# A change to a kernel

A Trainium2 kernel in Tile for eight cores. Each change is traced through the code before it is run; then its result is given, and at the end why.

## The inputs

From the reference program:

~~~python
kernel_name = 'mk_vit_tower_d1_tok_img256_2c0ea5'
~~~

The reference program's inputs, by name, type and shape, before any split over the cores:

~~~text
x: bfloat16 [4, 64, 512, 64]
L0_tok_W: bfloat16 [256, 1152]
L0_attn_W_qkv: bfloat16 [256, 768]
L0_attn_b_qkv: bfloat16 [768]
L0_attn_W_out: bfloat16 [256, 256]
L0_attn_b_out: bfloat16 [256]
L0_ffn_router_w: bfloat16 [8, 256]
L0_ffn_w1: bfloat16 [8, 256, 256]
L0_ffn_b1: bfloat16 [8, 256]
L0_ffn_w2: bfloat16 [8, 256, 256]
L0_ffn_b2: bfloat16 [8, 256]
~~~

## The kernel

This version passes the check below.

~~~python
from contextlib import ExitStack
import ml_dtypes
import numpy as np
import concourse.bass as bass
import concourse.tile as tile
from concourse import mybir
from concourse.libnrt import PhysicalAddress, logical_to_physical_core_id
from concourse.replica_groups import get_dma_mask_from_physical
BF = mybir.dt.bfloat16
F32 = mybir.dt.float32
ACT = mybir.ActivationFunctionType
ALU = mybir.AluOpType
AX = mybir.AxisListType
PS = bass.MemoryType.PSUM
GROUPS = [list(range(8))]
SHIFT = 1.0 / 16.0
ROWS = [
    (("R", 0), ("R", 8)), (("R", 2), ("R", 6)), (("R", 4), ("I", 4)), (("I", 2), ("I", 6)),
    (("R", 1), ("R", 7)), (("R", 3), ("R", 5)), (("I", 1), ("I", 7)), (("I", 3), ("I", 5)),
]
def _bf16(v):
    u = np.asarray(v, np.float32).view(np.uint32)
    r = (u + 0x7FFF + ((u >> 16) & 1)) & np.uint32(0xFFFF0000)
    return r.view(np.float32)
def _coef(kind, f, p):
    a = 2.0 * np.pi * ((f * p) % 16) / 16.0
    c = np.cos(a) if kind == "R" else -np.sin(a)
    return 0.0 if abs(c) < 1e-9 else c
def _dft_tables():
    scales = []
    for j in range(8):
        vals = sorted({abs(_coef(k, f, j)) for pr in ROWS for (k, f) in pr} - {0.0})
        s = np.linspace(1.0, 2.0, 20001)
        err = np.zeros_like(s)
        for v in vals:
            err = np.maximum(err, np.abs(_bf16((s * v).astype(np.float32)) / (s * v) - 1))
        scales.append(float(s[int(np.argmin(err))]))
    tab = np.zeros((8, 8, 2), np.float32)
    for j in range(8):
        for kt, pr in enumerate(ROWS):
            for h, (kind, f) in enumerate(pr):
                tab[j, kt, h] = _bf16(np.float32(scales[j] * _coef(kind, f, j)))
    return tab, scales
def _peer(arm, rank):
    node = arm.node_id_4
    logical = arm.logical - arm.logical % 8 + rank
    phys = logical_to_physical_core_id(logical, node, trn_type="TRN2")
    pa = PhysicalAddress.from_phys(phys, node_id=node)
    return pa, get_dma_mask_from_physical(arm.pa.phys, phys)
def _route(arm, src, dst):
    base, node = arm.logical - arm.logical % 8, arm.node_id_4
    a, b = (logical_to_physical_core_id(base + r, node, trn_type="TRN2") for r in (src, dst))
    return get_dma_mask_from_physical(a, b)
def input_shard_spec():
    return {"x": (("core_a", "core_b"), None, None, "hbm")}
def kernel(tc, ins, outs):
    nc = tc.nc
    x = ins["x"]
    out = outs[0]
    V, A, T, G, S = nc.vector, nc.scalar, nc.tensor, nc.gpsimd, nc.sync
    pid = nc.sync.partition_id()
    pid_sa = nc.partition_id(engines=(mybir.EngineType.SP, mybir.EngineType.Activation))
    tab, scales = _dft_tables()
    cst = np.zeros((128, 128 + 64 + 64 + 4), np.float32)
    cst[:, 0:128] = np.eye(128)
    cst[:, 128:192] = np.concatenate([np.eye(64), np.eye(64)], 0)
    for j in range(8):
        for kt in range(8):
            col = 192 + (j // 2) * 16 + kt * 2 + j % 2
            sign = -1.0 if kt >= 4 and j % 2 else 1.0
            cst[0:64, col] = sign * tab[j, kt, 0]
            cst[64:128, col] = sign * tab[j, kt, 1]
    for p in range(36):
        cst[p, 256 + p % 4] = 1.0
    cst_d = nc.inline_tensor(cst.astype(ml_dtypes.bfloat16), name="dftconst")
    mts = np.zeros((4, 128, 16, 64), np.float32)
    for jp in range(4):
        for p in range(128):
            mts[jp, p, :, p % 64] = cst[p, 192 + 16 * jp:192 + 16 * jp + 16]
    mts_d = nc.inline_tensor(mts.reshape(512, 1024).astype(ml_dtypes.bfloat16), name="dftmats")
    with ExitStack() as st:
        const = st.enter_context(tc.tile_pool(name="const", bufs=1))
        big = st.enter_context(tc.tile_pool(name="big", bufs=1))
        small = st.enter_context(tc.tile_pool(name="small", bufs=6))
        dram = st.enter_context(tc.tile_pool(name="dram", bufs=2, space=bass.MemoryType.DRAM))
        hA = big.tile([128, 16, 256], F32, name="hA")
        lnT = big.tile([128, 2, 2048], BF, name="lnT")
        q2T = big.tile([128, 2, 2048], BF, name="q2T")
        w1 = big.tile([128, 8, 2, 256], BF, name="w1")
        w2 = big.tile([128, 8, 2, 256], BF, name="w2")
        qp = st.enter_context(tc.tile_pool(name="qp", bufs=2))
        xst = ExitStack()
        xp = xst.enter_context(tc.tile_pool(name="xp", bufs=1))
        work = xst.enter_context(tc.tile_pool(name="work", bufs=3))
        cb = const.tile([128, 260], BF, name="cb")
        A.dma_start(out=cb[:], in_=cst_d[:, :])
        ident = cb[:, 0:128]
        Wn = const.tile([128, 2, 1152], BF, name="Wn")
        S.dma_start(out=Wn[:], in_=ins["L0_tok_W"][:, :].rearrange("(h p) f -> p h f", p=128))
        XR = [xp.tile([128, 8, 8, 32], BF, name=f"XR{c}") for c in range(4)]
        XA = xp.tile([128, 8, 32, 32], BF, name="XA")
        XB = xp.tile([128, 8, 32, 32], BF, name="XB")
        xr = x[0].rearrange("c (k q p) v -> q c k p v", k=32, q=2, p=8)
        Wqkv = const.tile([128, 2, 768], BF, name="Wqkv")
        Wo = const.tile([128, 2, 256], BF, name="Wo")
        g1 = const.tile([1, 1], F32, name="g1")
        G.memset(g1[:], 0.0)
        A.activation(g1[:], g1[:], ACT.Gelu)
        Ms = [xp.tile([128, 16, 64], BF, name=f"M{jp}") for jp in range(4)]
        for jp in range(2):
            S.dma_start(out=Ms[jp][:].rearrange("p q c -> p (q c)"), in_=mts_d[128 * jp:128 * jp + 128, :])
        boutb = const.tile([128, 256], BF, name="boutb")
        for ch in range(4):
            ks = slice(8 * ch, 8 * ch + 8)
            (A if ch == 0 else S).dma_start(out=XR[ch][64:128], in_=xr[1, :, ks])
            S.dma_start(out=XR[ch][0:64], in_=xr[0, :, ks])
            if ch == 0:
                for jp in range(2, 4):
                    S.dma_start(out=Ms[jp][:].rearrange("p q c -> p (q c)"), in_=mts_d[128 * jp:128 * jp + 128, :])
                S.dma_start(out=Wqkv[:], in_=ins["L0_attn_W_qkv"][:, :].rearrange("(h p) f -> p h f", p=128))
                S.dma_start(out=boutb[:], in_=ins["L0_attn_b_out"][:].partition_broadcast(128))
                S.dma_start(out=Wo[:], in_=ins["L0_attn_W_out"][:, :].rearrange("(h p) f -> p h f", p=128))
        sm = const.tile([38, 128], BF, name="sm")
        bkrow = const.tile([1, 256], BF, name="bkrow")
        xe = const.tile([64, 32], BF, name="xe")
        b2r = const.tile([128, 256], BF, name="b2r")
        S.dma_start(out=w1[:], in_=ins["L0_ffn_w1"][:, :, :].rearrange("e (h p) f -> p e h f", p=128))
        S.dma_start(out=w2[:], in_=ins["L0_ffn_w2"][:, :, :].rearrange("e (h p) f -> p e h f", p=128))
        bkv = const.tile([128, 256], BF, name="bkv")
        E0 = const.tile([128, 128], BF, name="E0")
        V.memset(E0[:], 0.0)
        V.memset(E0[0:1, :], 1.0 / (256.0 * SHIFT))
        onesn = const.tile([128, 128], BF, name="onesn")
        V.memset(onesn[:], -1.0 / 256.0)
        zero = const.tile([128, 128], BF, name="zero")
        G.memset(zero[:], 0.0)
        mhalf = const.tile([128, 4], F32, name="mhalf")
        G.memset(mhalf[:], -0.5)
        G.memset(bkv[:], 0.0)
        ones = const.tile([128, 128], BF, name="ones")
        V.memset(ones[:], 1.0)
        identf = const.tile([128, 128], F32, name="identf")
        revi = const.tile([128, 4, 8], F32, name="revi")
        scp = const.tile([128, 4], F32, name="scp")
        scm = const.tile([128, 4], F32, name="scm")
        for j in range(8):
            hs = slice(64 * (j % 2), 64 * (j % 2) + 64)
            G.memset(scp[hs, j // 2:j // 2 + 1], 1.0 / (4.0 * scales[j]))
            G.memset(scm[hs, j // 2:j // 2 + 1], -1.0 / (4.0 * scales[j]))
        WX = const.tile([128, 8, 256], BF, name="WX")
        Wqc = const.tile([128, 2, 256], BF, name="Wqc")
        WkA = const.tile([128, 2, 256], BF, name="WkA")
        Wvo = const.tile([128, 2, 256], BF, name="Wvo")
        smv = const.tile([128, 2], BF, name="smv")
        bvo = const.tile([128, 256], F32, name="bvo")
        smT = const.tile([128, 38], BF, name="smT")
        b1f = const.tile([128, 16], F32, name="b1f")
        bq1 = const.tile([128, 2], F32, name="bq1")
        b2z = const.tile([128, 4, 256], BF, name="b2z")
        mskf = const.tile([128, 4], F32, name="mskf")
        kvr = const.tile([128, 516], F32, name="kvr")
        KVP = const.tile([128, 2, 258], F32, name="KVP")
        KVb = const.tile([128, 2, 256], BF, name="KVb")
        invn = const.tile([128, 16], F32, name="invn")
        G.memset(KVP[:, :, 257:258], 0.0)
        def piece_even(ch, i):
            ks = slice(8 * ch, 8 * ch + 8)
            xq = XR[ch][:].rearrange("c k p v -> c p k v")
            d, sl = i % 2, i // 2
            src = d ^ sl
            V.tensor_copy(XA[64 * d:64 * d + 64, sl::2, ks, :], xq[64 * src:64 * src + 64, d::2])
        def piece_odd_first(ch, q):
            i, hf = q // 2, q % 2
            ks = slice(8 * ch, 8 * ch + 8)
            xq = XR[ch][:].rearrange("c k p v -> c p k v")
            sl = slice(i + 4 * hf, i + 4 * hf + 3, 2)
            A.activation(XB[64 * i:64 * i + 64, sl, ks, :], xq[64:128, sl], ACT.Copy)
        def piece_odd_second(ch, q):
            i, hf = q // 2, q % 2
            xq = XR[ch][:].rearrange("c k p v -> c p k v")
            d, lo = 1 - i, 1 if ch == 0 else 0
            dst = XB[64 * d:64 * d + 64, i + 4 * hf:i + 4 * hf + 3:2]
            G.tensor_copy(dst[:, :, 8 * ch + lo - 1:8 * ch + 7, :], xq[0:64, d + 4 * hf:d + 4 * hf + 3:2, lo:8, :])
            if ch == 3:
                G.tensor_copy(dst[:, :, 31, :], xe[:].unsqueeze(1).broadcast_to([64, 2, 32]))
        E = mybir.EngineType
        order = ExitStack()
        order.enter_context(tc.manual_schedule(engines={E.PE, E.Activation, E.DVE, E.Pool}))
        msum = const.tile([128, 2, 2], F32, name="msum")
        bm = const.tile([128, 2], F32, name="bm")
        mj = const.tile([128, 256], BF, name="mjunk")
        bks = const.tile([1, 2], F32, name="bks")
        with tc.tile_pool(name="prep", bufs=1) as prep, \
                tc.tile_pool(name="pps", bufs=1, space=PS) as pps:
            warm = pps.tile([128, 512], F32, name="warm")
            for _ in range(9):
                T.matmul(warm[:], lhsT=E0[:], rhs=ones[:].unsqueeze(1).broadcast_to([128, 4, 128]), start=True, stop=True)
            WT = prep.tile([128, 8, 256], BF, name="WT")
            gidx = {("R", f): f for f in range(9)}
            gidx.update({("I", f): 9 + f for f in range(9)})
            Wg = Wn[:].rearrange("p h (g c) -> p h g c", c=64)
            Wp = prep.tile([128, 8, 2, 2, 64], BF, name="Wp")
            G.dma_start(out=sm[0:16, :], in_=ins["L0_ffn_b1"][:, :].rearrange("e (h p) -> (e h) p", p=128))
            G.dma_start(out=sm[16:22, :], in_=ins["L0_attn_b_qkv"][:].rearrange("(a p) -> a p", p=128))
            G.dma_start(out=sm[22:38, :], in_=ins["L0_ffn_router_w"][:, :].rearrange("e (h p) -> (e h) p", p=128))
            G.dma_start(out=bkrow[:], in_=ins["L0_attn_b_qkv"][256:512].unsqueeze(0))
            G.dma_start(out=xe[:], in_=x[0, :, 511, :])
            for kt, (a, b) in enumerate(ROWS):
                ga, gb = gidx[a], gidx[b]
                V.tensor_copy(Wp[:, kt], Wg[:, :, ga:gb + 1:gb - ga, :])
            for k2 in range(4):
                pt = pps.tile([128, 2, 256], BF, name="pt", bufs=3)
                for i in range(2):
                    for h in range(2):
                        T.transpose(pt[:, i, 128 * h:128 * h + 128],
                                    Wp[:, 2 * k2 + i, h].rearrange("p g c -> p (g c)"), ident)
                if k2 % 2 == 0:
                    A.activation(WT[:, 2 * k2:2 * k2 + 2, :], pt[:], ACT.Copy)
                else:
                    V.tensor_copy(WT[:, 2 * k2:2 * k2 + 2, :], pt[:])
            for q in range(2):
                piece_even(0, q)
            pws = []
            for jp in range(4):
                pw = pps.tile([128, 2, 256], F32, name="pw", bufs=4)
                pws.append(pw)
                for par in range(2):
                    use = [kt for kt in range(4 * par, 4 * par + 4) if np.any(tab[2 * jp:2 * jp + 2, kt])]
                    for i, kt in enumerate(use):
                        T.matmul(pw[:, par, :], lhsT=Ms[jp][:, 2 * kt:2 * kt + 2, :].rearrange("p q c -> p (q c)"),
                                 rhs=WT[:, kt, :], start=i == 0, stop=i == len(use) - 1)
            for q in range(4):
                piece_odd_second(0, q)
            piece_odd_first(0, 0)
            piece_odd_first(0, 1)
            for jp in range(4):
                pw = pws[jp]
                if jp < 2:
                    piece_even(0, 2 + jp)
                Es = prep.tile([128, 256], F32, name="Es", bufs=2)
                A.activation(Es[:], pw[:, 0, :], ACT.Identity, scale=scp[:, jp:jp + 1])
                if jp < 2:
                    piece_odd_first(0, 2 + jp)
                if jp == 3:
                    A.activation(mj[0:1, :], bkrow[:], ACT.Copy, scale=1.0 / 256.0, accum_out=bks[:, 0:1])
                    continue
                for sl, sc in enumerate((scp, scm)):
                    V.scalar_tensor_tensor(WX[:, 2 * jp + sl, :], pw[:, 1, :], sc[:, jp:jp + 1], Es[:], ALU.mult, ALU.add)
            for sl, sc in enumerate((scp, scm)):
                V.scalar_tensor_tensor(WX[:, 6 + sl, :], pws[3][:, 1, :], sc[:, 3:4], Es[:], ALU.mult, ALU.add)
            for h in range(2):
                A.activation(mj[:], Wqkv[:, h, 256:512], ACT.Copy, scale=1.0 / 256.0, accum_out=msum[:, h, 1:2])
                V.tensor_scalar(WkA[:, h, :], Wqkv[:, h, 256:512], msum[:, h, 1:2], None, ALU.subtract)
            V.tensor_scalar(bkv[0:1, :], bkrow[:], bks[:, 0:1], None, ALU.subtract)
        kvst = ExitStack()
        kcc = kvst.enter_context(tc.collective(replica_groups=GROUPS, shared_outs=[kvr[:]], sems=1, stream="kv"))
        q4 = {}
        def q_mm(g, c, pq):
            ts = slice(512 * g, 512 * g + 512)
            for h in range(2):
                T.matmul(pq[:], lhsT=Wqc[:, h, 128 * c:128 * c + 128], rhs=lnT[:, h, ts],
                         start=h == 0, stop=h == 1)
        def q_sq(g, c, pq):
            A.activation(q2T[:, c, 512 * g:512 * g + 512], pq[:], ACT.Square, bias=bq1[:, c:c + 1], scale=1024.0)
        def q_4(g, c):
            ts = slice(512 * g, 512 * g + 512)
            q4[g, c] = qp.tile([128, 512], BF, name=f"q4{c}")
            V.tensor_tensor(q4[g, c][:], q2T[:, c, ts], q2T[:, c, ts], ALU.mult)
        def q_sum(g, pn):
            for tt in range(4):
                for c in range(2):
                    T.matmul(pn[:, tt:tt + 1], lhsT=q4[g, c][:, 128 * tt:128 * tt + 128],
                             rhs=ones[:, 0:1], start=c == 0, stop=c == 1)
        qs = {}
        def q_max(g, pn):
            qs[g] = small.tile([128, 4], F32, name="qs")
            V.tensor_scalar(qs[g][:], pn[:, 0:4], (1e-19 * 2.0 ** 20) ** 2, None, ALU.max)
        def q_pow(g):
            G.tensor_tensor(invn[:, 4 * g:4 * g + 4], qs[g][:], mhalf[:], ALU.pow)
        with tc.tile_pool(name="s1ps", bufs=1, space=PS, reuse_waits="tile") as sp:
            psG = [sp.tile([128, 512], F32, name=f"psG{c}") for c in range(2)]
            PH = [sp.tile([128, 512], F32, name=f"PH{i}") for i in range(3)]
            PT = sp.tile([128, 4, 128], BF, name="PT")
            PK = [sp.tile([128, 512], F32, name=f"PK{i}") for i in range(2)]
            mv, lnh, nmr, rstd, k2, k2s, k2p = {}, {}, {}, {}, {}, {}, {}
            def p_trans(t):
                for h in range(2):
                    T.transpose(PT[:, h, :], lnh[t][:, 128 * h:128 * h + 128], ident)
            def p_tok(t, lo=0, hi=8):
                j, o = t // 2, t % 2
                Xs = XA if o == 0 else XB
                for p in range(lo, hi):
                    T.matmul(PH[t % 3][:, 0:256], lhsT=Xs[:, p, 4 * j:4 * j + 4, :], rhs=WX[:, p, :],
                             start=p == 0, stop=p == 7)
            def p_keys(t):
                pk, ts = PK[t % 2], slice(128 * t, 128 * t + 128)
                for h in range(2):
                    T.matmul(pk[:, 0:256], lhsT=lnT[:, h, ts], rhs=WkA[:, h, :], start=h == 0, stop=h == 1)
            def p_gram(t):
                for c in range(2):
                    if t == 0:
                        T.matmul(psG[c][:, 0:384], lhsT=zero[:], rhs=ones[:].unsqueeze(1).broadcast_to([128, 3, 128]),
                                 start=True, stop=False, skip_group_check=True)
                    cs = slice(128 * c, 128 * c + 128)
                    T.matmul(psG[c][:, 0:256], lhsT=lnh[t][:, cs], rhs=k2p[t][:],
                             start=False, stop=t == 15, skip_group_check=True)
                    T.matmul(psG[c][:, 256:384], lhsT=k2p[t][:, cs], rhs=k2p[t][:, cs],
                             start=False, stop=t == 15, skip_group_check=True)
            def a_lnT(t):
                A.activation(lnT[:, :, 128 * t:128 * t + 128], PT[:, 0:2, :], ACT.Copy)
            def a_norm(t):
                lnh[t] = work.tile([128, 256], BF, name="lnh", bufs=5)
                A.activation(lnh[t][:], PH[t % 3][:, 0:256], ACT.Identity, bias=nmr[t][:], scale=rstd[t][:])
            def a_square(t):
                k2[t] = work.tile([128, 256], F32, name="k2")
                k2s[t] = small.tile([128, 1], F32, name="k2s")
                A.activation(k2[t][:], PK[t % 2][:, 0:256], ACT.Square, accum_out=k2s[t][:])
            def v_stats_k2p(t, u):
                if 0 <= t < 16:
                    st6 = small.tile([128, 6], F32, name="st6")
                    mv[t] = small.tile([128, 2], F32, name="mv")
                    V.bn_stats(st6[:], PH[t % 3][:, 0:256])
                if 0 <= u < 16:
                    rk = small.tile([128, 1], F32, name="rk")
                    V.tensor_scalar(k2s[u][:], k2s[u][:], 1e-7, None, ALU.add)
                if 0 <= t < 16:
                    V.bn_aggr(mv[t][:], st6[:])
                if 0 <= u < 16:
                    V.reciprocal(rk[:], k2s[u][:])
                if 0 <= t < 16:
                    V.tensor_scalar(mv[t][:, 1:2], mv[t][:, 1:2], 1e-5, None, ALU.add)
                    V.tensor_scalar(mv[t][:, 0:1], mv[t][:, 0:1], -1.0, None, ALU.mult)
                if 0 <= u < 16:
                    k2p[u] = work.tile([128, 256], BF, name="k2p")
                    V.tensor_scalar(k2p[u][:], k2[u][:], rk[:], None, ALU.mult)
            def v_h(t):
                V.tensor_tensor(hA[:, t, :], PH[t % 3][:, 0:256], boutb[:], ALU.add)
            def g_rstd(t):
                rstd[t] = small.tile([128, 1], F32, name="rstd")
                nmr[t] = small.tile([128, 1], F32, name="nmr")
                G.tensor_tensor(rstd[t][:], mv[t][:, 1:2], mhalf[:, 0:1], ALU.pow)
                G.tensor_scalar(nmr[t][:], mv[t][:, 0:1], rstd[t][:], SHIFT, ALU.mult, ALU.add)
            WvT = work.tile([128, 2, 256], BF, name="WvT", bufs=1)
            def values_weights(i):
                if i == 0:
                    for h in range(2):
                        T.matmul(psG[1][:, 256:512], lhsT=onesn[:], rhs=WkA[:, h, :], start=h == 0, stop=False)
                    T.matmul(psG[1][:, 256:512], lhsT=E0[:], rhs=bkv[:], start=False, stop=True)
                    for h in range(2):
                        V.tensor_tensor(WkA[:, h, :], WkA[:, h, :], psG[1][:, 256:512], ALU.add)
                    for c in range(2):
                        for h in range(2):
                            T.transpose(PT[:, 2 * c + h, :], Wqkv[:, h, 512 + 128 * c:512 + 128 * c + 128], ident)
                    A.activation(WvT[:].rearrange("p c f -> p (c f)"), PT[:].rearrange("p c f -> p (c f)"), ACT.Copy)
                elif i == 1:
                    for h in range(2):
                        for c in range(2):
                            T.matmul(psG[0][:, 256 * h:256 * h + 256], lhsT=WvT[:, c, 128 * h:128 * h + 128], rhs=Wo[:, c, :],
                                     start=c == 0, stop=c == 1)
                    A.activation(Wvo[:], psG[0][:].rearrange("p (h f) -> p h f", h=2), ACT.Copy)
                    T.transpose(PT[:, 0, 0:38], sm[:], cb[0:38, 0:38])
                    A.activation(smT[:], PT[:, 0, 0:38], ACT.Copy)
                    A.activation(smv[:], smT[:, 20:22], ACT.Copy, scale=1.0 / (256.0 * SHIFT))
                else:
                    for c in range(2):
                        T.matmul(psG[1][:, 0:256], lhsT=smv[:, c:c + 1].broadcast_to([128, 128]), rhs=Wo[:, c, :],
                                 start=c == 0, stop=False)
                    for h in range(2):
                        T.matmul(psG[1][:, 0:256], lhsT=onesn[:], rhs=Wvo[:, h, :], start=False, stop=h == 1)
                    T.matmul(psG[1][:, 256:258], lhsT=ones[:], rhs=smT[:, 16:18], start=True, stop=True)
                    A.activation(bvo[:], psG[1][:, 0:256], ACT.Copy)
                    A.activation(bm[:], psG[1][:, 256:258], ACT.Copy, scale=1.0 / 256.0)
                    A.activation(b1f[:], smT[:, 0:16], ACT.Copy)
            def q_shift(ps):
                for c in range(2):
                    for h in range(2):
                        T.matmul(ps[:, c:c + 1], lhsT=Wqc[:, h, 128 * c:128 * c + 128], rhs=ones[:, 0:1], start=h == 0, stop=h == 1)
                V.scalar_tensor_tensor(bq1[:], ps[:, 0:2], -1024.0 * SHIFT, bq1[:], ALU.mult, ALU.add)
            def late_weights(s):
                if s == 11:
                    G.memset(b2r[:], 0.0)
                    G.memset(b2r[32:64, :], 1.0)
                    G.dma_start(out=b2r[0:32, :], in_=ins["L0_ffn_b2"][:, :].unsqueeze(1).broadcast_to([8, 4, 256]))
                    G.tensor_tensor(bm[:, 0:1], bm[:, 0:1], bm[:, 1:2], ALU.add)
                    G.tensor_scalar(bq1[:], smT[:, 16:18], bm[:, 0:1], 1024.0, ALU.subtract, ALU.mult)
                elif s == 12:
                    for h in range(2):
                        A.activation(mj[:], Wqkv[:, h, 0:256], ACT.Copy, scale=1.0 / 256.0, accum_out=msum[:, h, 0:1])
                    for h in range(2):
                        G.tensor_tensor(Wvo[:, h, :], Wvo[:, h, :], bvo[:], ALU.add)
                elif s == 13:
                    for h in range(2):
                        V.tensor_scalar(Wqc[:, h, :], Wqkv[:, h, 0:256], msum[:, h, 0:1], None, ALU.subtract)
                elif s == 14:
                    G.tensor_copy(identf[:], ident)
                    G.tensor_copy(mskf[:], cb[:, 256:260])
                    for e in range(8):
                        G.memset(revi[:, :, e], float(8 - e))
            piece_odd_second(1, 0)
            piece_odd_first(1, 0)
            for s in range(19):
                n1 = s + 1
                t2 = 2 <= s < 18
                if s == 16:
                    q_shift(PK[0])
                if s < 16:
                    p_tok(s, 0, 4)
                if t2:
                    p_trans(s - 2)
                    a_lnT(s - 2)
                if s < 16:
                    p_tok(s, 4, 8)
                else:
                    q_mm((s - 16) // 2 if s < 18 else 1, (s - 16) % 2, PH[(1, 2, 0)[s - 16]])
                if s == 17:
                    q_sq(0, 0, PH[1])
                if 4 <= s < 16:
                    p_gram(s - 4)
                if 1 <= s < 17:
                    a_norm(s - 1)
                if s < 3:
                    values_weights(s)
                if t2:
                    p_keys(s - 2)
                    a_square(s - 2)
                if s == 18:
                    q_sq(0, 1, PH[2])
                    q_sq(1, 0, PH[0])
                if n1 < 12:
                    piece_odd_first(n1 // 4 + 1, n1 % 4)
                v_stats_k2p(s, s - 3)
                if n1 < 12:
                    piece_odd_second(n1 // 4 + 1, n1 % 4)
                if s < 16:
                    g_rstd(s)
                if s == 0:
                    piece_even(1, 0)
                if n1 < 12:
                    piece_even(n1 // 4 + 1, n1 % 4)
                if s < 16:
                    v_h(s)
                if s == 16:
                    p_gram(12)
                if s >= 16:
                    p_gram(s - 3)
                late_weights(s)
                if s == 18:
                    q_4(0, 0)
                    q_4(0, 1)
            junk = [work.tile([128, 128], F32, name=f"junk{c}", bufs=1) for c in range(2)]
            def kv_copy(c):
                A.activation(KVP[:, c, 0:256], psG[c][:, 0:256], ACT.Copy)
            def kv_norm(c):
                V.scalar_tensor_tensor(junk[c][:], psG[c][:, 256:384], 1.0, identf[:], ALU.mult, ALU.mult,
                                       accum_out=KVP[:, c, 256:257])
            kv_copy(0)
            kv_norm(1)
            kv_copy(1)
            kv_norm(0)
            q_sum(0, PK[0])
            q_max(0, PK[0])
            for arm in tc.SwitchCoreId([mybir.EngineType.Pool], n=256):
                pa, mask = _peer(arm, (arm.logical % 8) ^ 1)
                kcc.remote_dma(kvr[:], KVP[:].rearrange("p c f -> p (c f)"), remote_sem=kcc.sems[0],
                               pid=pa.pnc, routing_id=pa.rid, dma_engine_mask=mask)
                kcc.wait_inc(kcc.sems[0], bin(mask).count("1"), acquire=[kvr[:]])
            kvst.close()
            q_mm(1, 1, PH[1])
            q_mm(2, 0, PH[2])
            q_mm(2, 1, PH[0])
            q_sq(1, 1, PH[1])
            q_sq(2, 0, PH[2])
            q_sq(2, 1, PH[0])
            q_4(1, 0)
            q_4(1, 1)
            q_sum(1, PK[1])
            q_max(1, PK[1])
            q_mm(3, 0, PH[1])
            q_mm(3, 1, PH[2])
            q_sq(3, 0, PH[1])
            q_sq(3, 1, PH[2])
            q_4(2, 0)
            q_4(2, 1)
        xst.close()
        late = st.enter_context(tc.tile_pool(name="late", bufs=1))
        stg = late.tile([128, 8, 4096], BF, name="stg")
        xT = lnT
        ov = out[:, :, :].flatten().rearrange("(r v j k x) -> k v r j x", r=8, v=32, j=8, k=4, x=512)
        with tc.tile_pool(name="fps", bufs=1, space=PS, reuse_waits="tile") as sp, \
                tc.tile_pool(name="ffn", bufs=2) as fp, \
                tc.collective(replica_groups=GROUPS, shared_outs=[stg[:]], sems=12, stream="out") as occ:
            state = {}
            PB = sp.tile([128, 2, 256], F32, name="PB")
            PU = [sp.tile([128, 2, 2, 128], BF, name=f"PU{i}") for i in range(2)]
            rs_, s2_, s1_, mv_, cw_, l2_ = {}, {}, {}, {}, {}, {}
            def n_start(g):
                cw_[g] = fp.tile([128, 128], BF, name="cw")
                G.memset(cw_[g][:], 0.0)
                rs_[g] = small.tile([128, 4], F32, name="rs")
                s2_[g] = small.tile([128, 4], F32, name="s2")
                s1_[g] = small.tile([128, 4], F32, name="s1")
            def n_t2(g, tp, bank):
                for i in range(2):
                    t = 4 * g + 2 * tp + i
                    for c in range(2):
                        T.matmul(bank[:, i, :], lhsT=q2T[:, c, 128 * t:128 * t + 128], rhs=KVb[:, c, :],
                                 start=c == 0, stop=c == 1)
            def n_res(g, tp, bank):
                for i in range(2):
                    t = 4 * g + 2 * tp + i
                    V.scalar_tensor_tensor(hA[:, t, :], bank[:, i, :], invn[:, t:t + 1], hA[:, t, :], ALU.mult, ALU.add)
            def n_var(g, tp):
                mvg = mv_[g, tp] = small.tile([128, 2, 2], F32, name="mvg")
                ps = slice(2 * tp, 2 * tp + 2)
                sts = [small.tile([128, 6], F32, name="st6") for _ in range(2)]
                for i in range(2):
                    V.bn_stats(sts[i][:], hA[:, 4 * g + 2 * tp + i, :])
                for i in range(2):
                    V.bn_aggr(mvg[:, i, :], sts[i][:])
                V.tensor_scalar(rs_[g][:, ps], mvg[:, :, 1], 1e-5, None, ALU.add)
            def n_pow(g, tp):
                ps = slice(2 * tp, 2 * tp + 2)
                G.tensor_tensor(rs_[g][:, ps], rs_[g][:, ps], mhalf[:, 0:2], ALU.pow)
            def n_s2(g, tp):
                ps = slice(2 * tp, 2 * tp + 2)
                V.scalar_tensor_tensor(s2_[g][:, ps], mv_[g, tp][:, :, 0], -1.0, rs_[g][:, ps], ALU.mult, ALU.mult)
            def n_l2(g, tp):
                for i in range(2):
                    tt = 2 * tp + i
                    l2 = l2_[g, tt] = fp.tile([128, 256], BF, name="l2", bufs=4)
                    if g >= 2 or g == 0 and i == 0:
                        A.activation(l2[:], hA[:, 4 * g + tt, :], ACT.Identity, bias=s2_[g][:, tt:tt + 1],
                                     scale=rs_[g][:, tt:tt + 1])
                    else:
                        G.tensor_scalar(l2[:], hA[:, 4 * g + tt, :], rs_[g][:, tt:tt + 1], s2_[g][:, tt:tt + 1],
                                        ALU.mult, ALU.add)
            def n_tr(g, tp):
                for i in range(2):
                    for h in range(2):
                        T.transpose(PU[tp][:, h, i, :], l2_[g, 2 * tp + i][:, 128 * h:128 * h + 128], ident)
            def n_xT(g, tp):
                t0 = 512 * g + 256 * tp
                A.activation(xT[:, :, t0:t0 + 256], PU[tp][:].rearrange("p h t k -> p h (t k)"), ACT.Copy)
            def r_logits(g, bank):
                pL = bank[:, 0, 0:32].rearrange("p (t e) -> p t e", t=4)
                rw = smT[:, 22:38].rearrange("p (e h) -> p h e", h=2)
                for tt in range(4):
                    t = 4 * g + tt
                    for h in range(2):
                        T.matmul(pL[:, tt, :], lhsT=xT[:, h, 128 * t:128 * t + 128], rhs=rw[:, h, :], start=h == 0, stop=h == 1)
            sel_, gap_, th_ = {}, {}, {}
            def r_top(g, bank, between=lambda: None):
                pL = bank[:, 0, 0:32].rearrange("p (t e) -> p t e", t=4)
                L = fp.tile([128, 4, 8], F32, name="L")
                V.tensor_copy(L[:], pL)
                sel, mx = [], []
                for i in range(2):
                    m = small.tile([128, 4], F32, name=f"m{i}")
                    V.tensor_reduce(m[:], L[:], AX.X, ALU.max)
                    eq = fp.tile([128, 4, 8], F32, name=f"eq{i}")
                    V.tensor_tensor(eq[:], L[:], m[:].unsqueeze(2).broadcast_to([128, 4, 8]), ALU.is_equal)
                    if i == 1:
                        gap = gap_[g] = small.tile([128, 4], F32, name="gap")
                        V.tensor_tensor(gap[:], mx[0][:], m[:], ALU.subtract)
                    V.tensor_tensor(eq[:], eq[:], revi[:], ALU.mult)
                    r = small.tile([128, 4], F32, name=f"r{i}")
                    V.tensor_reduce(r[:], eq[:], AX.X, ALU.max)
                    V.tensor_tensor(eq[:], revi[:], r[:].unsqueeze(2).broadcast_to([128, 4, 8]), ALU.is_equal)
                    sel.append(eq)
                    mx.append(m)
                    if i == 0:
                        between()
                        V.scalar_tensor_tensor(L[:], eq[:], -3.0e38, L[:], ALU.mult, ALU.add)
                sel_[g] = sel
                V.tensor_scalar(s1_[g][:], rs_[g][:], 1.0, None, ALU.add)
            def r_tanh(g):
                th_[g] = small.tile([128, 4], F32, name="th")
                A.activation(th_[g][:], gap_[g][:], ACT.Tanh, scale=0.5)
            def r_cw(g):
                cw, sel, th = cw_[g], sel_[g], th_[g]
                wt = [small.tile([128, 4], F32, name=f"wt{i}") for i in range(2)]
                V.tensor_scalar(wt[0][:], th[:], 0.5, 0.5, ALU.mult, ALU.add)
                V.tensor_scalar(wt[1][:], th[:], -0.5, 0.5, ALU.mult, ALU.add)
                for i in range(2):
                    V.tensor_tensor(sel[i][:], sel[i][:], wt[i][:].unsqueeze(2).broadcast_to([128, 4, 8]), ALU.mult)
                V.tensor_tensor(cw[:, 0:32].rearrange("p (e t) -> p t e", t=4), sel[0][:], sel[1][:], ALU.add)
                V.tensor_copy(cw[:, 32:36], s2_[g][:])
            def r_cT(g):
                pc = PU[0][:, 0, 0, :]
                T.transpose(pc, cw_[g][:], ident)
                cT = fp.tile([128, 128], BF, name="cT")
                V.tensor_copy(cT[:], pc)
                cd = dram.tile([32, 128], BF, name="cd")
                G.dma_start(out=cd[:, :], in_=cT[0:32, :])
                state[g] = (cT, cd, s1_[g])
            def r_cB(g):
                cT, cd, s1 = state[g]
                cB = fp.tile([128, 8, 512], BF, name="cB")
                G.dma_start(out=cB[:].rearrange("p e t -> p (e t)"),
                            in_=cd[:, :].rearrange("a b -> (a b)").partition_broadcast(128))
                state[g] = (cT, cB, s1)
            def prelim(g):
                n_start(g)
                for tp in range(2):
                    n_t2(g, tp, PB)
                    n_res(g, tp, PB)
                    n_var(g, tp)
                    n_pow(g, tp)
                    n_s2(g, tp)
                    n_l2(g, tp)
                    yield
                for tp in range(2):
                    n_tr(g, tp)
                    n_xT(g, tp)
                    yield
                r_logits(g, PB)
                r_top(g, PB)
                r_tanh(g)
                r_cw(g)
                r_cT(g)
                r_cB(g)
                yield
            hTs = {}
            NH = 14
            def up(g, e, half=None):
                lo, n = (0, 512) if half is None else (256 * half, 256)
                ts = slice(512 * g + lo, 512 * g + lo + n)
                if (g, e) not in hTs:
                    hTs[g, e] = fp.tile([128, 2, 512], BF, name="hT", bufs=NH)
                hT = hTs[g, e]
                for m in range(2):
                    pg = sp.tile([128, 512], F32, name="pg", bufs=3)
                    for h in range(2):
                        T.matmul(pg[:, 0:n], lhsT=w1[:, e, h, 128 * m:128 * m + 128], rhs=xT[:, h, ts], start=h == 0, stop=h == 1)
                    A.activation(hT[:, m, lo:lo + n], pg[:, 0:n], ACT.Gelu, bias=b1f[:, 2 * e + m:2 * e + m + 1])
            def scale(g, e, half=None):
                ts = slice(0, 512) if half is None else slice(256 * half, 256 * half + 256)
                n = ts.stop - ts.start
                hT = hTs[g, e][:, :, ts]
                V.tensor_tensor(hT, hT, state[g][1][:, e, ts].unsqueeze(1).broadcast_to([128, 2, n]), ALU.mult)
            def down(g, tts):
                cT, _, s1 = state[g]
                acc = sp.tile([128, 2, 256], F32, name="acc", bufs=2)
                T.matmul(acc[:, 0:len(tts), :], lhsT=cT[:], rhs=b2z[:, tts[0]:tts[-1] + 1, :],
                         start=True, stop=False, skip_group_check=True)
                for i, tt in enumerate(tts):
                    for e in range(8):
                        for m in range(2):
                            T.matmul(acc[:, i, :], lhsT=hTs[g, e][:, m, 128 * tt:128 * tt + 128], rhs=w2[:, e, m, :],
                                     start=False, stop=e == 7 and m == 1, skip_group_check=True)
                    if i == len(tts) - 1:
                        for k, t2 in enumerate(tts):
                            V.scalar_tensor_tensor(stg[:, 0, 1024 * g + 256 * t2:1024 * g + 256 * t2 + 256], hA[:, 4 * g + t2, :],
                                                   s1[:, t2:t2 + 1], acc[:, k, :], ALU.mult, ALU.add)
                        chunk(g, 256 * tts[0], 256 * len(tts))
                    yield
            n_sent = iter(range(12))
            def chunk(g, lo, n):
                i = next(n_sent)
                sl = slice(1024 * g + lo, 1024 * g + lo + n)
                for arm in tc.SwitchCoreId([mybir.EngineType.Pool], n=256):
                    rank = arm.logical % 8
                    if rank:
                        pa, mask = _peer(arm, 0)
                        occ.remote_dma(stg[:, rank, sl], stg[:, 0, sl], remote_sem=occ.sems[i],
                                       pid=pa.pnc, routing_id=pa.rid, dma_engine_mask=mask)
                    else:
                        occ.wait_entry_barrier(synchronizes=[stg[:, 1:8, sl]])
                        inc = sum(bin(_route(arm, r, 0)).count("1") for r in range(1, 8))
                        occ.wait_inc(occ.sems[i], inc, acquire=[stg[:, 1:8, sl]])
                last.append((g, lo, n))
                if g < 3:
                    stores()
            last = []
            def stores():
                with tc.If((pid if last[0][0] < 3 else pid_sa) == 0):
                    for g, lo, n in last:
                        for k in range(4):
                            eng = A if g == 3 and k >= 2 else S
                            eng.dma_start(out=ov[k, :, :, 2 * g + lo // 512, lo % 512:lo % 512 + n],
                                          in_=stg[32 * k:32 * k + 32, :, 1024 * g + lo:1024 * g + lo + n])
                last.clear()
            def bank():
                return sp.tile([128, 2, 256], F32, name="acc", bufs=2)
            def vals_mm(g, tp, ps):
                for i in range(2):
                    t = 4 * g + 2 * tp + i
                    for h in range(2):
                        T.matmul(ps[:, 256 * i:256 * i + 256], lhsT=lnT[:, h, 128 * t:128 * t + 128], rhs=Wvo[:, h, :],
                                 start=h == 0, stop=h == 1)
            def vals_add(g, tp, ps):
                t = 4 * g + 2 * tp
                V.tensor_tensor(hA[:, t:t + 2, :].rearrange("p t f -> p (t f)"),
                                hA[:, t:t + 2, :].rearrange("p t f -> p (t f)"), ps[:], ALU.add)
            vb = {}
            def vals_copy(g, tp, ps):
                vb[g, tp] = fp.tile([128, 2, 256], BF, name="vb", bufs=4)
                A.activation(vb[g, tp][:].rearrange("p t f -> p (t f)"), ps[:], ACT.Copy)
            def vals_late(g, tp):
                for i in range(2):
                    t = 4 * g + 2 * tp + i
                    G.tensor_tensor(hA[:, t, :], hA[:, t, :], vb[g, tp][:, i, :], ALU.add)
            def pgb():
                return sp.tile([128, 512], F32, name="pg", bufs=3)
            def warm(n):
                wb = sp.tile([128, 512], F32, name="pg", bufs=3)
                for _ in range(n):
                    T.matmul(wb[:], lhsT=ident, rhs=WX[:, 0:2, :], start=True, stop=True)
            def b2_mask(tt):
                G.tensor_scalar(b2z[:, tt, :], b2r[:], mskf[:, tt:tt + 1], None, ALU.mult)
            p0, p1, p2 = pgb(), pgb(), pgb()
            a0, a1 = bank(), bank()
            vals_mm(0, 0, p0)
            vals_mm(0, 1, p1)
            vals_mm(1, 0, p2)
            vals_add(0, 0, p0)
            vals_add(0, 1, p1)
            GT = fp.tile([128, 2, 256], BF, name="GT", bufs=1)
            rn = small.tile([128, 2], F32, name="rn")
            kv2 = kvr[:].rearrange("p (c f) -> p c f", c=2)
            V.tensor_tensor(rn[:], KVP[:, :, 256], kv2[:, :, 256], ALU.add)
            V.tensor_scalar(rn[:], rn[:], 1e-24, None, ALU.max)
            G.tensor_tensor(rn[:], rn[:], mhalf[:, 0:2], ALU.pow)
            q_pow(0)
            q_pow(1)
            for c in range(2):
                V.tensor_tensor(GT[:, c, :], KVP[:, c, 0:256], kv2[:, c, 0:256], ALU.add)
            for k in range(2):
                for c in range(2):
                    T.matmul(a1[:, k, :], lhsT=GT[:, c, 128 * k:128 * k + 128], rhs=Wvo[:, c, :], start=c == 0, stop=c == 1)
            vals_add(1, 0, p2)
            for k in range(2):
                V.tensor_scalar(KVb[:, k, :], a1[:, k, :], rn[:, k:k + 1], 1.0 / 64.0, ALU.mult, ALU.mult)
            p0 = pgb()
            vals_mm(1, 1, p0)
            n_start(0)
            n_start(1)
            n_t2(0, 0, PB)
            n_t2(0, 1, a0)
            vals_add(1, 1, p0)
            for tt in range(2):
                b2_mask(tt)
            n_res(0, 0, PB)
            n_var(0, 0)
            n_pow(0, 0)
            n_res(0, 1, a0)
            a1 = bank()
            n_t2(1, 0, a1)
            p1 = pgb()
            vals_mm(2, 0, p1)
            vals_copy(2, 0, p1)
            n_t2(1, 1, PB)
            p2 = pgb()
            vals_mm(2, 1, p2)
            vals_copy(2, 1, p2)
            warm(2)
            n_s2(0, 0)
            n_var(0, 1)
            n_l2(0, 0)
            n_pow(0, 1)
            n_tr(0, 0)
            n_xT(0, 0)
            p1 = pgb()
            vals_mm(3, 0, p1)
            vals_copy(3, 0, p1)
            b2_mask(2)
            n_res(1, 0, a1)
            n_s2(0, 1)
            n_var(1, 0)
            n_l2(0, 1)
            n_pow(1, 0)
            up(0, 0, 0)
            n_tr(0, 1)
            p2 = pgb()
            vals_mm(3, 1, p2)
            n_xT(0, 1)
            vals_copy(3, 1, p2)
            n_res(1, 1, PB)
            n_s2(1, 0)
            n_l2(1, 0)
            up(0, 0, 1)
            r_logits(0, a0)
            n_var(1, 1)
            n_pow(1, 1)
            r_top(0, a0, between=lambda: n_s2(1, 1))
            n_l2(1, 1)
            up(0, 1)
            n_tr(1, 0)
            n_xT(1, 0)
            up(0, 2)
            r_tanh(0)
            r_cw(0)
            pn = a1[:].rearrange("p a b -> p (a b)")
            q_sum(2, pn)
            q_max(2, pn)
            up(0, 3)
            n_tr(1, 1)
            n_xT(1, 1)
            r_cT(0)
            q_4(3, 0)
            q_4(3, 1)
            b2_mask(3)
            up(0, 4)
            r_logits(1, PB)
            q_pow(2)
            r_cB(0)
            vals_late(2, 0)
            vals_late(2, 1)
            r_top(1, PB)
            up(0, 5)
            q_sum(3, pn)
            q_max(3, pn)
            q_pow(3)
            up(0, 6)
            up(0, 7)
            r_tanh(1)
            r_cw(1)
            up(1, 0)
            up(1, 1)
            r_cT(1)
            up(1, 2)
            up(1, 3)
            for e in range(8):
                scale(0, e, 0)
            r_cB(1)
            vals_late(3, 0)
            vals_late(3, 1)
            for e in range(8):
                scale(0, e, 1)
            for e in range(4, NH - 8):
                up(1, e)
            order.close()
            done, scaled = NH, 8
            pre = iter(())
            for g in range(4):
                if g < 2:
                    pre = prelim(g + 2)
                for tts in ((0, 1), (2, 3)) if g < 3 else ((0,), (1,), (2,), (3,)):
                    for _ in down(g, tts):
                        for _ in range(2):
                            if done < min(8 * g + 16, 32, 8 * g + NH + 2):
                                up(done // 8, done % 8)
                                done += 1
                            if scaled < done:
                                scale(scaled // 8, scaled % 8)
                                scaled += 1
                            next(pre, None)
            stores()
~~~

## The check

Each version is built for the chip and then run in the instruction-level simulator with its race detector on. The run must end, and the outputs must be finite and agree with the reference within bounds. A version can fail by a data race, a semaphore race, a deadlock, NaN or inf, wrong values, a read of memory that it has not written, or a refusal by the build. The simulator fills memory that was never written with NaN and refuses most reads of bytes that still belong to an earlier tile. Tile gives a tile its slot at its first write; tiles of one tag take their slots in the order in which the code first writes them, while other ready work may be reordered; a deadlock over slots is found when the kernel is built.

## Change 1, to the kernel above

~~~diff
--- before.py
+++ after.py
@@ -341,26 +341,26 @@
                 G.tensor_tensor(rstd[t][:], mv[t][:, 1:2], mhalf[:, 0:1], ALU.pow)
                 G.tensor_scalar(nmr[t][:], mv[t][:, 0:1], rstd[t][:], SHIFT, ALU.mult, ALU.add)
             WvT = work.tile([128, 2, 256], BF, name="WvT", bufs=1)
-            def values_weights(i):
+            def key_bias():
+                for h in range(2):
+                    T.matmul(psG[1][:, 256:512], lhsT=onesn[:], rhs=WkA[:, h, :], start=h == 0, stop=False)
+                T.matmul(psG[1][:, 256:512], lhsT=E0[:], rhs=bkv[:], start=False, stop=True)
+            def key_bias_add():
+                for h in range(2):
+                    V.tensor_tensor(WkA[:, h, :], WkA[:, h, :], psG[1][:, 256:512], ALU.add)
+            def values_pe(i):
                 if i == 0:
-                    for h in range(2):
-                        T.matmul(psG[1][:, 256:512], lhsT=onesn[:], rhs=WkA[:, h, :], start=h == 0, stop=False)
-                    T.matmul(psG[1][:, 256:512], lhsT=E0[:], rhs=bkv[:], start=False, stop=True)
-                    for h in range(2):
-                        V.tensor_tensor(WkA[:, h, :], WkA[:, h, :], psG[1][:, 256:512], ALU.add)
                     for c in range(2):
                         for h in range(2):
-                            T.transpose(PT[:, 2 * c + h, :], Wqkv[:, h, 512 + 128 * c:512 + 128 * c + 128], ident)
-                    A.activation(WvT[:].rearrange("p c f -> p (c f)"), PT[:].rearrange("p c f -> p (c f)"), ACT.Copy)
+                            T.matmul(psG[0][:, 256 * c + 128 * h:256 * c + 128 * h + 128],
+                                     lhsT=Wqkv[:, h, 512 + 128 * c:512 + 128 * c + 128], rhs=ident, start=True, stop=True)
                 elif i == 1:
+                    T.matmul(psG[1][:, 0:38], lhsT=sm[:], rhs=cb[0:38, 0:38], start=True, stop=True)
+                elif i == 2:
                     for h in range(2):
                         for c in range(2):
                             T.matmul(psG[0][:, 256 * h:256 * h + 256], lhsT=WvT[:, c, 128 * h:128 * h + 128], rhs=Wo[:, c, :],
                                      start=c == 0, stop=c == 1)
-                    A.activation(Wvo[:], psG[0][:].rearrange("p (h f) -> p h f", h=2), ACT.Copy)
-                    T.transpose(PT[:, 0, 0:38], sm[:], cb[0:38, 0:38])
-                    A.activation(smT[:], PT[:, 0, 0:38], ACT.Copy)
-                    A.activation(smv[:], smT[:, 20:22], ACT.Copy, scale=1.0 / (256.0 * SHIFT))
                 else:
                     for c in range(2):
                         T.matmul(psG[1][:, 0:256], lhsT=smv[:, c:c + 1].broadcast_to([128, 128]), rhs=Wo[:, c, :],
@@ -368,6 +368,15 @@
                     for h in range(2):
                         T.matmul(psG[1][:, 0:256], lhsT=onesn[:], rhs=Wvo[:, h, :], start=False, stop=h == 1)
                     T.matmul(psG[1][:, 256:258], lhsT=ones[:], rhs=smT[:, 16:18], start=True, stop=True)
+            def values_act(i):
+                if i == 0:
+                    A.activation(WvT[:].rearrange("p c f -> p (c f)"), psG[0][:], ACT.Copy)
+                elif i == 1:
+                    A.activation(smT[:], psG[1][:, 0:38], ACT.Copy)
+                    A.activation(smv[:], smT[:, 20:22], ACT.Copy, scale=1.0 / (256.0 * SHIFT))
+                elif i == 2:
+                    A.activation(Wvo[:], psG[0][:].rearrange("p (h f) -> p h f", h=2), ACT.Copy)
+                else:
                     A.activation(bvo[:], psG[1][:, 0:256], ACT.Copy)
                     A.activation(bm[:], psG[1][:, 256:258], ACT.Copy, scale=1.0 / 256.0)
                     A.activation(b1f[:], smT[:, 0:16], ACT.Copy)
@@ -396,7 +405,6 @@
                     G.tensor_copy(mskf[:], cb[:, 256:260])
                     for e in range(8):
                         G.memset(revi[:, :, e], float(8 - e))
-            piece_odd_second(1, 0)
             piece_odd_first(1, 0)
             for s in range(19):
                 n1 = s + 1
@@ -412,14 +420,17 @@
                     p_tok(s, 4, 8)
                 else:
                     q_mm((s - 16) // 2 if s < 18 else 1, (s - 16) % 2, PH[(1, 2, 0)[s - 16]])
+                if s == 0:
+                    key_bias()
+                    values_pe(0)
+                elif s < 4:
+                    values_pe(s)
                 if s == 17:
                     q_sq(0, 0, PH[1])
-                if 4 <= s < 16:
+                if 5 <= s < 16:
                     p_gram(s - 4)
                 if 1 <= s < 17:
                     a_norm(s - 1)
-                if s < 3:
-                    values_weights(s)
                 if t2:
                     p_keys(s - 2)
                     a_square(s - 2)
@@ -428,17 +439,22 @@
                     q_sq(1, 0, PH[0])
                 if n1 < 12:
                     piece_odd_first(n1 // 4 + 1, n1 % 4)
+                if 1 <= s < 5:
+                    values_act(s - 1)
+                if s == 4:
+                    p_gram(0)
                 v_stats_k2p(s, s - 3)
-                if n1 < 12:
-                    piece_odd_second(n1 // 4 + 1, n1 % 4)
                 if s < 16:
                     g_rstd(s)
                 if s == 0:
+                    piece_odd_second(1, 0)
+                    key_bias_add()
                     piece_even(1, 0)
                 if n1 < 12:
+                    piece_odd_second(n1 // 4 + 1, n1 % 4)
                     piece_even(n1 // 4 + 1, n1 % 4)
-                if s < 16:
-                    v_h(s)
+                if 1 <= s < 17:
+                    v_h(s - 1)
                 if s == 16:
                     p_gram(12)
                 if s >= 16:
~~~

### Trace

1. Hunks in order.
 - Hunk 1 splits `values_weights` into `key_bias`, `key_bias_add`, `values_pe(i)` and `values_act(i)`. The value-weight transposes move from `PT` to fp32 matmuls into `psG[0]`, and the `sm` transpose moves to `psG[1][:, 0:38]`.
 - Hunk 2 starts `values_act`, which holds the ACT copies into `WvT`, `smT`, `smv`, `Wvo`, `bvo`, `bm` and `b1f`.
 - Hunk 3 removes `piece_odd_second(1, 0)` from before the loop.
 - Hunk 4 places `key_bias()` and `values_pe(0)` at s=0 and `values_pe(s)` at s=1..3. It starts the in-loop grams at s=5 and drops the `values_weights(s)` call.
 - Hunk 5 places `values_act(s - 1)` for s=1..4, `p_gram(0)` at s=4, `key_bias_add` and the odd pieces later in s=0, and `v_h(s - 1)` for s=1..16.

2. Are the new transposing matmuls legal, and do they give the same values? `lhsT=Wqkv[:, h, 512 + 128 * c:...]` is [128,128] and `rhs=ident` is [128,128], so the output is the block transposed, in fp32, at columns 256c+128h. The largest end is 256+128+128=512 fp32, which is 2 KiB, one bank. Each has `start=True, stop=True`. The Trainium skill's PSUM page says a first matmul clears written-bits over the bank but not data, so the four finished blocks survive. `WvT` flattened as "p (c f)" has f=128h+k, the same layout as before. For `sm`, lhsT is [38,128] and rhs is [38,38], giving [128,38], which fits `psG[1][:, 0:38]`. Both hold.

3. Does the key bias survive in `psG[1]`? At s=0 `key_bias` fills columns 256:512 with one group of three matmuls, closed by `stop=True`. `key_bias_add` reads it on VectorE later in s=0. `values_pe(1)` writes the same bank at s=1, after that read in code order, and Tile orders same-bank accesses of two engines. `WkA` is first read by `p_keys(0)` at s=2, after the add. Closed by that order.

4. Moved pieces: does `p_tok` meet data not yet written? `piece_odd_second(1, 0)` now runs at s=0 and fills XB columns 7..14 for its slots. `p_tok(1)` uses j=0, columns 0:4, all from chunk 0. `p_tok(3)` uses columns 4:8; its column 7 needs chunk 1 pieces q=0..3, which run at s=0 (q=0 and q=1), s=1 (q=2) and s=2 (q=3). All precede s=3.

5. `v_h(s - 1)`: does `PH` last long enough? At s it reads `PH[(s-1) % 3]`; that bank is next written by `p_tok(s+2)`. The last trip, s=16, reads `PH[0]`, while `q_mm` at s=16 writes `PH[1]`, at s=17 `PH[2]`, and only at s=18 `PH[0]`. t runs 0..15, so all of `hA` is filled.

6. Now the pipeline of `values_pe` against `values_act`, by hand. Within one trip, `values_pe(s)` stands after `p_tok(s, 4, 8)`, while `values_act(s - 1)` stands later, after `a_norm`, `p_keys` and `piece_odd_first`.
 - s=0: `values_pe(0)` fills `psG[0]`.
 - s=1: `values_pe(1)` fills `psG[1][:, 0:38]`; then `values_act(0)` writes `WvT` from `psG[0]`.
 - s=2: `values_pe(2)` reads `WvT` (written at s=1) and `Wo`, and rewrites `psG[0]`; then `values_act(1)` writes `smT` and `smv`.
 - s=3: `values_pe(3)` takes the `else` branch; then `values_act(2)` writes `Wvo`.
 - s=4: `values_act(3)` reads `psG[1]`, then `p_gram(0)` overwrites it.

7. What does the `else` branch at s=3 need? It reads `smv` and `smT[:, 16:18]`, written at s=2, which is enough. It also has `T.matmul(psG[1][:, 0:256], lhsT=onesn[:], rhs=Wvo[:, h, :], start=False, stop=h == 1)`. Is `Wvo` written by then? Its only writers are `A.activation(Wvo[:], psG[0][:]...)` in `values_act(2)` and the `G.tensor_tensor(Wvo[:, h, :], ...)` of s=12. `values_act(2)` is called when s-1=2, that is at s=3, after `values_pe(3)` in the same trip. So the matmul precedes the first write of `Wvo` in code order.

8. Could a dependency put the write first? Dependencies are formed from the access history in code order, so the later copy gets a write-after-read edge behind the matmul, not ahead of it. PE is also under `tc.manual_schedule`, with nothing putting this matmul after the copy. In the earlier form, `values_weights(1)` wrote `Wvo` at s=1 and the reads came at s=2; here the distance has shrunk below zero. Every other link of the chain has one full trip between copy and consumer; this one alone needs the preceding step's copy within the same trip.

9. What follows? `Wvo` is a `const` tile with `bufs=1` and its own tag, with no earlier memset or DMA in the printed code. The simulator fills memory never written with NaN, so the operand holds no valid data. Were it to run on, `psG[1][:, 0:256]` would be NaN, `bvo` would copy it, and at s=12 `Wvo` would gain `bvo` and spoil all values. The read itself is met first.

10. Remaining places, briefly. `p_gram(0)` at s=4 opens both banks after `values_act(3)`, and `values_act(2)` has already read `psG[0]`; `p_gram(1)` follows at s=5, so no gram is lost. `k2p[0]` is made at s=3 by `v_stats_k2p(3, 0)`, before s=4. `bm` and `b1f` are written at s=4; `bm` is used from s=11 and `b1f` only in `up`, after the loop. No second fault appears.

11. Weighing: the read of `Wvo` by `values_pe(3)` ahead of its first write is certain on every schedule, since no instruction writes that tile earlier. Later NaN in `bvo` would be its consequence, and a complaint by the builder about an unplaced tile would be another face of the same read. The forecast is a failure by a read of never-written memory.

Verdict before the run: it reads memory that it has not written, or goes out of bounds (chance of passing: 3 in 100).

### Result

The version read memory that it had not written, or went out of bounds.

~~~text
concourse.bass_interp.WorkerFailure: Worker process crashed during simulation: 1 (exit code 1), 2 (exit code 1), 3 (exit code 1), 4 (exit code 1), 5 (exit code 1), 6 (exit code 1), 7 (exit code 1), 8 (exit code 1)
Worker 1 raised RuntimeError: Attempt to read data for sbuf tensor Wvo_202 (id: 44) accessed memory that's uninitialized
(The other workers' errors are in this exception's `raised`, and on stderr.)
~~~

## Trying a fix

Step 7 found it: the uninitialized `Wvo_202` is the tile `Wvo`, read by `values_pe(3)` before `values_act(2)` in trip s=3. A repair needs the copy first; issuing `values_pe(3)` at s=4 keeps one trip between copy and consumer.

~~~diff
--- before.py
+++ after.py
@@ -424,6 +424,8 @@
                     key_bias()
                     values_pe(0)
-                elif s < 4:
+                elif s < 3:
                     values_pe(s)
+                elif s == 4:
+                    values_pe(3)
                 if s == 17:
                     q_sq(0, 0, PH[1])
~~~

At s=4 `Wvo` holds the copy of s=3, and `smv` and `smT` that of s=2. The matmuls into `psG[1]` still precede `values_act(3)`, which precedes `p_gram(0)` in the same trip. The closer matmul and copy only add a wait, since every dependency still points back in code order. What remains is a second fault that the early stop hid, such as in the moved pieces or the fp32 transposes; none shows in the code. Chance of passing: 93 in 100.

The patched version passed the check.

The run confirms that the order fault is gone and that the early stop hid no second fault that the check can find; the patched version was not run on a chip. The patch cures the fault and keeps the split. It gives up the one-trip gap between the last matmuls into `psG[1]` and their copies, now both at s=4. Calling `values_act(2)` ahead of `values_pe(3)` at s=3 would also supply the order.

## Why change 1 failed

The rule comes from the code and the message: an operand such as this matmul's `rhs` needs a write earlier in code order, because a write that stands later can only be ordered behind the read. Before the change, `values_weights(1)` wrote `Wvo` one trip before `values_weights(2)` read it.

A chip would be harmed too (not run): the matmul would take whatever bytes lie in that SBUF, `bvo` would copy the sum, and s=12 would add it into `Wvo`.

The trace in hindsight. The forecast was right and by the true cause; steps 6 to 8 decided it. Recounted: the matmul blocks end at 512 fp32 columns, `piece_odd_second` for chunk 1 fills XB columns 7 to 14, `PH[0]` is rewritten only at s=18, and `k2p[0]` is made at s=3. One sentence of step 3 is false: `WkA` is not first read by `p_keys(0)`, since `key_bias` already reads it at s=0 as `rhs=WkA[:, h, :]`; `p_keys(0)` is its first reader after the add, so the step's conclusion stands. Step 5's `p_tok(s+2)` is the next writer only up to s=13; the banks read at s=14 and s=15 are next written by `q_mm` at s=16 and s=17, still after the read. Step 8 is wrong that every other link has a full trip between copy and consumer: `values_act(1)` copies `smT` and makes `smv` from it in the same call, in the right order. Step 9's closing claim is confirmed: the build succeeded and the simulator refused the read. Step 11's mention of a builder complaint was a guess. Step 10 named no second fault, and the patched version passes with `p_gram(0)` still at s=4 behind `values_act(3)`.

To carry over. When a helper is split into a producer half and a copy half called with different step offsets, list for each operand the trip and the position within it of its first write, and compare them with its first read in code order.
